# A change to a kernel

A Trainium2 kernel in raw Bass for eight cores. Each change is traced through the code before it is run; then its result is given, and at the end why.

## The inputs

The reference program's inputs, by name, type and shape, before any split over the cores:

~~~text
L0_attn_x: float32 [2, 1024, 128]
L0_attn_W_qkv: float32 [128, 384]
L0_attn_b_qkv: float32 [384]
L0_attn_W_proj: float32 [128, 128]
L0_attn_b_proj: float32 [128]
L0_ffn_gate_w: float32 [128, 16]
L0_ffn_gate_b: float32 [16]
L0_ffn_shared_wg: float32 [128, 64]
L0_ffn_shared_wu: float32 [128, 64]
L0_ffn_shared_wd: float32 [64, 128]
L0_ffn_experts_wg: float32 [16, 128, 64]
L0_ffn_experts_wu: float32 [16, 128, 64]
L0_ffn_experts_wd: float32 [16, 64, 128]
~~~

## The kernel

This version passes the check below. Parts that the changes do not touch are left out, as marked.

~~~python
from contextlib import ExitStack
import numpy as np
from concourse import mybir
F32 = mybir.dt.float32
F32R = mybir.dt.float32r
BF16 = mybir.dt.bfloat16
ALU = mybir.AluOpType
ACT = mybir.ActivationFunctionType
AX_X = mybir.AxisListType.X
CORES = 8
P = 128
B, T, C = 2, 1024, 128
H = 16
DH = C // H
E = 16
I = 64
NCH = E // 2
N = NCH + 1
EPS = 1e-5
SHARING = CORES // B
OWN = T // SHARING
NT = T // P
NI = OWN // P
SLAB = 512
NS = T // SLAB
TPS = SLAB // P
BANK = 512
# ... lines 28 to 39 stand in the diff
def slopes():
    start = 2.0 ** (-(2.0 ** -(np.log2(H) - 3)))
    return np.array([start * start ** i for i in range(H)], np.float32)
# ... lines 43 to 51 left out
def key_columns(core):
    pos = order_of(core)
    at = np.concatenate([pos[:SLAB], pos[:OWN], pos[SLAB:]])
# ... lines 55 to 57 left out
def key_column(p, s, i):
    if p == 1:
        return AGAIN + OWN + s * P
    return (AGAIN if s < NI and i == 0 else 0) + s * P
def positions(core):
    sl = slopes().astype(np.float64)
    pos = order_of(core)
    first = pos[:OWN].min()
# ... lines 66 to 82 stand in the diff
    d = np.abs(np.arange(P)[:, None] - np.arange(P)[None, :])
    table = -0.5 * sl[None, :, None] * d[:, None, :]
    sel = np.zeros((SEL, NCH, 2, I), bf)
# ... lines 86 to 93 left out
EARLY = {"identity": P, "gate_w": E, "gate_b": E}
# ... lines 95 to 97 left out
def lay_out(w):
    early = {"identity": np.eye(P, dtype=np.float32), "gate_w": w["gate_w"], "gate_b": np.tile(w["gate_b"], (P, 1))}
    late = {
        "w_q": w["W_qkv"][:, :C], "w_k": w["W_qkv"][:, C:2 * C], "w_v": w["W_qkv"][:, 2 * C:], "w_proj": w["W_proj"],
        "b_q": np.tile(w["b_qkv"][:C], (P, 1)), "b_k": w["b_qkv"][C:2 * C].reshape(C, 1),
        "b_v": np.tile(w["b_qkv"][2 * C:], (P, 1)), "b_proj": np.tile(w["b_proj"], (P, 1)),
# ... lines 104 to 114 left out
def columns(array, widths):
    views, at = [], 0
# ... lines 117 to 125 left out
DEPTH2 = 4
RING = 4
HID = 3
# ... lines 129 to 137 stand in the diff
    with ExitStack() as ctx:
        def sem(name):
            return ctx.enter_context(nc.semaphore(name))
        def sb(name, cols, dt=F32):
            return ctx.enter_context(nc.sbuf_tensor(name, [P, cols], dt))[:, :]
# ... lines 143 to 146 left out
        ident, gate_w, gate_b = columns(early, EARLY)
# ... lines 148 to 167 left out
        silu = [silu_all[:, k * SLAB:(k + 1) * SLAB] for k in range(HID)]
        hid = [hid_all[:, k * SLAB:(k + 1) * SLAB] for k in range(HID)]
        gated = [sb(f"gated{k}", SLAB) for k in range(2)]
        hid_parts = [[sb(f"hidden_{k}{c}", SLAB, F32R) for c in range(RING)] for k in ("high", "low")]
# ... lines 172 to 191 stand in the diff
        recip = sb("recip", NI * NG * GH).rearrange("p (g i j) -> p g i j", g=NG, i=NI)
        junk = silu_all[:, 0:2 * SLAB].rearrange("p (n t) -> p n t", n=2)
        y_sb = gated[0].rearrange("p (n t) -> p n t", n=2)
        y_first = hid_all[:, 0:NG * NI * GH * DV].rearrange("p (g i j k) -> p g i j k", g=NG, i=NI, j=GH)
# ... lines 196 to 200 left out
        ps = ctx.enter_context(nc.psum_tensor("psum", [P, 8 * BANK], F32))
        bank = [ps[:, b * BANK:(b + 1) * BANK] for b in range(8)]
        gate_ps, up_ps, wt_ps, aux_ps, shared_ps, out_ps = bank[0:2], bank[2:4], bank[4], bank[5], bank[6], bank[7]
        tile_ps, score_ps, acc_ps = bank[0:2], bank[2:4], (bank[4], bank[7])
        yt_ps, mx_ps = aux_ps[:, 0:NI * GH * JW], bank[6][:, 0:OWN]
# ... lines 206 to 208 left out
        early_s, late_s, select_s, ident_bf_s = sem("early"), sem("late"), sem("select"), sem("identity_bf_in")
        raw_s = [sem(f"raw_weights_{k}") for k in range(4)]
        rows_init_s, zeros_s = sem("rows_init"), sem("zeros")
# ... lines 212 to 216 left out
        v_zeros_s, v_more_zeros_s, v_ones_s = sem("v_zeros"), sem("v_more_zeros"), sem("v_ones")
        class Norm:
            def __init__(self, nth, nth_low, tile, tiles, bank_, turned, turned_low, loaded=None):
                self.nth, self.nth_low, self.tile, self.tiles, self.loaded = nth, nth_low, tile, tiles, loaded
                cols = slice(tiles.start * P, tiles.stop * P)
# ... lines 222 to 226 left out
        class Ffn:
            def __init__(self, name, ns, width, norms):
# ... lines 229 to 231 left out
                (self.logits_s, self.z_s, self.tanh_s, self.link_s, self.chosen_s, self.split_s, self.parts_s,
                 self.wt_ps_s, self.wt_s, self.gate_s, self.silu_s, self.up_s, self.gated_s, self.w_s, self.hid_s,
                 self.high_s, self.low_s, self.down_s, self.sum_s, self.turned_s, self.half_s, self.x_s) = (
                    sem(f"{name}_{k}") for k in (
# ... lines 236 to 240 left out
        norm1 = [Norm(s, s, s * TPS, tiles_of(s), (aux_ps, out_ps)[s], xT[0], xT[1], x_in_s[s]) for s in range(NS)]
        norm2 = [Norm(NS + s, None, NT + s * TPS, tiles_of(s), aux_ps, xT2, None) for s in range(NS)]
        norm3 = Norm(2 * NS, NS, 2 * NT, range(NI), aux_ps, xT[0], xT[1])
# ... lines 244 to 257 stand in the diff
        x_bias_s, proj_turned_s, proj_yt_s, proj_s, x_proj_s = (
            sem("x_bias"), sem("proj_turned"), sem("proj_yT"), sem("proj"), sem("x_proj"))
        store_s = sem("store")
        def piece(raw, w, at, size, rows=P):
            return raw, w[0][0:rows, at:at + size], w[1][0:rows, at:at + size]
        PIECES = [piece(raw_gu[:, 0:GU_FIRST], w_gu, 0, GU_FIRST), piece(raw_sd, w_dn, NCH * C, C, I),
                  piece(raw_dn, w_dn, 0, NCH * C), piece(raw_gu[:, GU_FIRST:], w_gu, GU_FIRST, GU - GU_FIRST)]
# ... lines 265 to 272 stand in the diff
            return up_ps[e % 2] if F is ffn1 else bank[e % DEPTH2][:, OWN:2 * OWN]
        def weights_of(F, e):
            return wt_ps if F is ffn1 else (wt_ps, aux_ps)[e % 2][:, 0:OWN]
# ... lines 276 to 289 left out
        def split_hidden(eng, F, n, done):
            rows = rows_of(n % N)
            eng.wait_ge(F.high_s, n + 1)
            eng.tensor_tensor(hid_parts[1][n % RING][rows, 0:F.width], hid[n % HID][rows, 0:F.width],
                              hid_parts[0][n % RING][rows, 0:F.width].bitcast(F32), ALU.subtract).then_inc(done, 1)
        with nc.Block() as block:
            @block.sync
            def _(sp):
                def load_decay(g):
                    at = g % DECAYS * GH
# ... lines 300 to 318 stand in the diff
                sp.dma_start(raw_gu[:, 0:GU_FIRST], d["gate_up"][:, 0:GU_FIRST]).then_inc(raw_s[0], 16)
                sp.dma_start(ident_bf, d["identity_bf"]).then_inc(ident_bf_s, 16)
                sp.dma_start(select[0:SEL], d["select"]).then_inc(select_s, 16)
                sp.dma_start(raw_sd, d["shared_down"]).then_inc(raw_s[1], 16)
                sp.dma_start(raw_dn, d["down"]).then_inc(raw_s[2], 16)
                sp.dma_start(raw_gu[:, GU_FIRST:], d["gate_up"][:, GU_FIRST:]).then_inc(raw_s[3], 16)
# ... lines 325 to 331 stand in the diff
                    load_decay(g)
                for g in range(NG):
                    load_group(0, g)
                for g in range(NG):
                    load_group(1, g)
                    if g < DECAYS:
                        sp.wait_ge(tile_free_s, (g + 1) * SLABS_TILES)
# ... lines 339 to 343 left out
            def _(pool):
# ... lines 345 to 360 left out
                def split_query():
                    q = q_all.rearrange("p (t c) -> p t c", c=COPIES)
                    pool.wait_ge(q_full_s, 1)
                    pool.wait_ge(rows_init_s, 32)
                    pool.tensor_copy(q[:, :, 0:3:2].bitcast(F32R),
                                     q_full.unsqueeze(2).to_broadcast([P, OWN, 2])).then_inc(q_high_s, 1)
                    pool.wait_ge(q_high_s, 1)
# ... lines 368 to 382 stand in the diff
                    pool.tensor_copy(high.bitcast(F32R), tops).then_inc(top_link_s, 1)
                    pool.wait_ge(top_link_s, G + 1)
                    pool.tensor_tensor(low, tops, high, ALU.subtract).then_inc(top_parts_s, 1)
# ... lines 386 to 396 stand in the diff
                    pool.memset(decay_all[:, n * quarter:(n + 1) * quarter], 0.0).then_inc(zeros_s, 1)
                def scale_first(g):
# ... lines 399 to 413 left out
                                   ALU.subtract).then_inc(gate_low_s, 1)
                inverse_deviation(norm1[1])
# ... lines 416 to 422 stand in the diff
                for n in range(NS * N - 1):
                    if n == 12:
                        inverse_deviation(norm2[0])
                        minus_mean(0)
                    split_hidden(pool, ffn1, n, ffn1.low_s)
                    if n == 4:
                        pool.wait_ge(v_zeros_s, 1)
                        pool.wait_ge(v_more_zeros_s, 1)
                        pool.memset(v_heads[:, :, :, DH:DV], 1.0).then_inc(v_ones_s, 1)
                    if n == 5:
                        pool.wait_ge(late_s, 16)
                        pool.tensor_scalar(b_q, b_q, SCALE, None, ALU.mult)
                        pool.tensor_scalar(w_q, w_q, SCALE, None, ALU.mult).then_inc(scaled_q_s, 1)
                    if n == 15:
# ... lines 437 to 462 stand in the diff
                        delta(G + 1 - NG)
                inverse_deviation(norm3)
                for n in range(N - 1):
                    split_hidden(pool, ffn2, n, ffn2.low_s)
            @block.scalar
            def _(act):
# ... lines 469 to 475 left out
                def normalise(s):
                    L = norm2[s]
# ... lines 478 to 489 left out
                def silu_of(F, n):
                    s, c = divmod(n, N)
                    rows = rows_of(c)
# ... lines 493 to 500 left out
                def hidden_high(F, n):
                    rows = rows_of(n % N)
# ... lines 503 to 505 left out
                    act.activation(hid_parts[0][n % RING][rows, 0:F.width], hid[n % HID][rows, 0:F.width],
                                   ACT.Copy).then_inc(F.high_s, 1)
                def sum_out(F, s):
                    act.wait_ge(F.down_s, (s + 1) * N)
                    if s > 0:
                        act.wait_ge(F.turned_s, s)
                    act.activation(out_sb[:, 0:F.width], out_ps[:, 0:F.width], ACT.Copy).then_inc(F.sum_s, 1)
                def keys_high(s):
# ... lines 514 to 535 stand in the diff
                        act.wait_ge(y_turned_s, G - 1)
                    act.activation(y_sb[:, G % 2], acc_ps[G % 2][:, 0:OWN], ACT.Copy).then_inc(y_s, 1)
                def factors(g):
                    act.wait_ge(delta_s, g + 1)
                    b = slice(g * SLABS_TILES, (g + 1) * SLABS_TILES)
                    act.activation(factor[:, b], factor[:, b], ACT.Exp).then_inc(factor_s, 1)
# ... lines 542 to 556 left out
                for n in range(NS * N):
# ... lines 558 to 565 left out
                    if n == 14:
                        turned(norm2[0])
# ... lines 568 to 575 stand in the diff
                maxima(0)
                keys_high(1)
# ... lines 578 to 586 stand in the diff
                sums(LAST - 1)
                act.activation(small[:, 1:2], small[:, 0:1], ACT.Silu)
                act.wait_ge(proj_turned_s, 1)
                act.activation(yT, gate_ps[0][:, 0:OWN], ACT.Copy).then_inc(proj_yt_s, 1)
# ... lines 591 to 601 left out
            def _(dve):
                def moments(L):
                    tile_stats(L)
                    mean_var(L)
                def tile_stats(L):
                    if L.loaded is not None:
                        dve.wait_ge(L.loaded, 16)
                    for n in L.tiles:
                        ins = dve.bn_stats(stats[:, 6 * n:6 * (n + 1)], x[:, n])
                    ins.then_inc(stats_s, 1)
                def mean_var(L):
                    dve.wait_ge(stats_s, L.nth + 1)
                    for n in L.tiles:
                        ins = dve.bn_aggr(mv[:, n], stats[:, 6 * n:6 * (n + 1)])
# ... lines 616 to 631 left out
                def route(F, s):
# ... lines 633 to 636 left out
                    for n in range(t.start, t.stop):
                        ins = dve.max(top8[:, n], sig[:, n, 0:E])
# ... lines 639 to 657 left out
                def hidden_of(F, n):
                    s, c = divmod(n, N)
                    rows, e = rows_of(c), n - s - 1
                    to = hid[n % HID][rows, 0:F.width]
# ... lines 662 to 679 left out
                def update(F, s):
                    dve.wait_ge(F.half_s, s + 1)
                    dve.wait_ge(F.turned_s, s + 1)
                    t = F.tiles[s]
                    dve.tensor_tensor(x[:, t], shared_ps[:, 0:F.width].rearrange("p (n c) -> p n c", n=F.tps), x[:, t],
                                      ALU.add).then_inc(F.x_s, 1)
                def keys_low(s):
                    high, low = k_parts
                    dve.wait_ge(k_high_s, s + 1)
                    dve.scalar_tensor_tensor(low, aux_ps, b_k, high, ALU.add,
                                             ALU.subtract).then_inc(k_low_s, 1)
                def query():
                    dve.wait_ge(q_ps_s, 1)
                    dve.wait_ge(scaled_q_s, 1)
# ... lines 694 to 703 stand in the diff
                    dve.tensor_tensor(
                        v_heads[:, s * TPS:(s + 1) * TPS, :, 0:DH],
                        aux_ps.rearrange("p (t h k) -> p t h k", t=TPS, h=H),
                        b_v.rearrange("p (h k) -> p h k", h=H).unsqueeze(1).to_broadcast([P, TPS, H, DH]),
                        ALU.add).then_inc(v_done_s, 1)
                def tile(b):
                    G, r = divmod(b, SLABS_TILES)
                    p, g = divmod(G, NG)
                    j, i = divmod(r, NI)
                    dve.wait_ge(tile_s, b + 1)
                    if p == 1:
                        dve.tensor_reduce(top[:, b:b + 1], tile_ps[b % 2], AX_X, ALU.max).then_inc(tile_free_s, 1)
                        return
                    if r == 0:
                        dve.wait_ge(decay_s[g % DECAYS], 16 * (g // DECAYS + 1))
                    if b >= 2:
                        dve.wait_ge(tile_free_s, b - 1)
# ... lines 721 to 731 stand in the diff
                    turned_ = yt_ps.rearrange("p (i j k) -> p i j k", i=NI, j=GH)[:, :, :, 0:DV]
                    if p == 0:
# ... lines 734 to 736 left out
                    dve.tensor_tensor(y_both[:, g % 2], turned_, y_first[:, g], ALU.add).then_inc(y_read_s, 1)
                    dve.wait_ge(y_read_s, G + 1)
                    dve.reciprocal(recip[:, g], y_both[:, g % 2, :, :, DH]).then_inc(recip_s, 1)
                    dve.wait_ge(recip_s, g + 1)
                    dve.tensor_tensor(
# ... lines 742 to 748 stand in the diff
                for L in norm1:
                    normalise(L)
# ... lines 751 to 761 left out
                for n in range(NS * N):
# ... lines 763 to 768 left out
                    if n == 11:
                        update(ffn1, 0)
                        dve.wait_ge(ffn1.x_s, 1)
                        moments(norm2[0])
                    if n == 15:
# ... lines 774 to 795 stand in the diff
                        dve.tensor_tensor(xs, xs, b_proj.unsqueeze(1).to_broadcast([P, NI, C]),
                                          ALU.add).then_inc(x_bias_s, 1)
                for G in range(LAST - 3, LAST):
# ... lines 799 to 801 left out
                dve.tensor_tensor(x[:, 0:NI], gate_ps[1][:, 0:OWN].rearrange("p (n c) -> p n c", n=NI), x[:, 0:NI],
                                  ALU.add).then_inc(x_proj_s, 1)
# ... lines 804 to 821 left out
            def _(pe):
                def turn(L):
                    for k, n in enumerate(L.tiles):
                        pe.wait_ge(xn_s, L.tile + k + 1)
                        ins = pe.transpose(L.ps[:, k * P:(k + 1) * P], x_n[:, n], ident)
                    ins.then_inc(xn_ps_s, 1)
                def logits(F, s):
                    pe.wait_ge(xt_low_s, F.norms[s].nth_low + 1)
                    to = logits_of(F, s)
                    for k in range(F.tps):
                        cols = slice((s * F.tps + k) * P, (s * F.tps + k + 1) * P)
                        pe.matmul(to[:, k].rearrange("p w e -> p (w e)"), xT[0][:, cols], w_gate, start=True,
                                  stop=False, skip_group_check=True)
                        ins = pe.matmul(to[:, k, 0], xT[1][:, cols], w_gate[:, 0:E], start=False, stop=True,
                                        skip_group_check=True)
                    ins.then_inc(F.logits_s, 1)
                def turn_weights(F, s):
# ... lines 839 to 841 left out
                    for n in range(F.tiles[s].start, F.tiles[s].stop):
                        ins = pe.transpose(aux_ps[0:3 * E].bitcast(BF16)[:, n * P:(n + 1) * P],
                                           wts_parts[:, n].rearrange("p k e -> p (k e)"), ident_bf)
                    ins.then_inc(F.wt_ps_s, 1)
                def product(F, out, at, s):
                    for k, (a, b) in enumerate(PARTS2):
                        ins = pe.matmul(out, w_gu[a][:, at:at + P], xT[b][:, F.cols[s]], start=(k == 0), stop=(k == 2))
# ... lines 849 to 887 left out
                def down(F, n):
# ... lines 889 to 895 left out
                    for k, (a, b) in enumerate(PARTS2):
# ... lines 897 to 900 left out
                        ins = pe.matmul(out_ps[:, 0:F.width], w_dn[a][rows, at:at + C],
# ... lines 902 to 904 left out
                def turn_sum(F, s):
# ... lines 906 to 911 left out
                    for k in range(F.tps):
                        ins = pe.transpose(shared_ps[:, k * P:(k + 1) * P], out_sb[:, k * P:(k + 1) * P], ident)
                    ins.then_inc(F.turned_s, 1)
                def keep_clock(bank_, times):
                    for _ in range(times):
                        pe.matmul(bank_, w_gu[0][:, 0:P], xT[0][:, T - SLAB:], start=True, stop=True)
# ... lines 918 to 937 left out
                def keys(s):
                    pe.matmul(aux_ps, w_k, xT2[:, s * SLAB:(s + 1) * SLAB], start=True, stop=True).then_inc(k_ps_s, 1)
                def query():
                    for i in range(NI):
                        ins = pe.matmul(shared_ps[:, i * P:(i + 1) * P], xT2[:, i * P:(i + 1) * P], w_q,
# ... lines 943 to 956 stand in the diff
                        ins = pe.matmul(aux_ps[:, n * P:(n + 1) * P], xT2[:, at:at + P], w_v, start=True, stop=True)
                    ins.then_inc(v_s, 1)
                def before(n):
                    if n == 11:
                        turn_sum(ffn1, 0)
                    if n == 14:
                        pe.wait_ge(ffn1.wt_s, NS)
                        turn(norm2[0])
# ... lines 965 to 973 stand in the diff
                        keys(0)
                        pe.wait_ge(ffn1.x_s, 1)
                        query()
                def tile(b):
                    G, r = divmod(b, SLABS_TILES)
                    p, g = divmod(G, NG)
# ... lines 980 to 1024 stand in the diff
                    p, g = divmod(G, NG)
                    if w == 0:
                        pe.wait_ge(v_done_s, 1)
                        pe.wait_ge(ffn1.hid_s, NS * N)
                    if G == 1 and s == 0:
                        pe.wait_ge(ffn1.sum_s, NS)
                    if p == 1 and g == 0 and s == 0:
                        pe.wait_ge(v_done_s, 2)
                    if p == 0 and s < NI:
                        pe.wait_ge(decayed_s, g * NI + s + 1)
                    else:
                        pe.wait_ge(exp_s, exps_of(w))
# ... lines 1037 to 1044 stand in the diff
                    pe.wait_ge(y_s, G + 1)
                    if G == 0:
                        pe.wait_ge(v_done_s, NS)
                    else:
                        pe.wait_ge(y_read_s, G)
                    for i in range(NI):
                        ins = pe.transpose(yt_ps[:, i * P:(i + 1) * P], y_sb[:, G % 2, i * P:(i + 1) * P], ident)
                    ins.then_inc(y_turned_s, 1)
# ... lines 1053 to 1064 left out
                pe.wait_ge(ident_bf_s, 16)
                pe.wait_ge(select_s, 16)
                gate_up(ffn1, 2)
# ... lines 1068 to 1109 stand in the diff
                keep_clock(score_ps[1], 4)
                pe.wait_ge(y_out_s, NG)
                for i in range(NI):
                    ins = pe.transpose(gate_ps[0][:, i * P:(i + 1) * P], y[:, i], ident)
                ins.then_inc(proj_turned_s, 1)
                pe.wait_ge(proj_yt_s, 1)
                for i in range(NI):
                    ins = pe.matmul(gate_ps[1][:, i * P:(i + 1) * P], yT[:, i * P:(i + 1) * P], w_proj,
# ... lines 1118 to 1145 left out
    for core in range(CORES):
# ... lines 1147 to 1153 left out
    for core in range(CORES):
        out[core // SHARING, order_of(core)[:OWN]] = r.results[core]["out_0_dram"]
    return out
~~~

## The check

Each version is built for the chip and then run in the instruction-level simulator with its race detector on. The run must end, and the outputs must be finite and agree with the reference within bounds. A version can fail by a data race, a semaphore race, a deadlock, NaN or inf, wrong values, a read of memory that it has not written, or a refusal by the build. The simulator fills memory that was never written with NaN and refuses most reads of bytes that still belong to an earlier tile.

## Change 1, to the kernel above

~~~diff
--- before.py
+++ after.py
@@ -28,12 +28,14 @@
 GH = 4
 NG = H // GH
 JW = 32
-VW = JW
+VW = 16
 DV = DH + 1
+VT = H * VW + JW - VW
 COPIES = 4
 STAGED = 2
 FIXED = COPIES - 1
 KEYS = T + OWN
+RAW = T + SLAB
 AGAIN = SLAB
 SEL = 96
 SCALE = float(DH) ** -0.5
@@ -66,17 +68,18 @@
     at, block = key_columns(core)
     mine = pos[block * P] // P
     coef = (at // P < mine) + 0.5 * (at // P == mine)
-    k_fixed = np.zeros((GH, DH, KEYS), np.float32)
+    staged = np.concatenate([np.arange(SLAB + OWN), np.arange(T, RAW)])
+    k_fixed = np.zeros((GH, DH, RAW), np.float32)
     k_fixed[:, 0:2] = -1
-    k_fixed[:, 2:4] = coef * (at - first)
-    k_fixed[:, 4:6] = coef
+    k_fixed[:, 2:4, staged] = coef * (at - first)
+    k_fixed[:, 4:6, staged] = coef
     since = (pos[:OWN] - first).reshape(NI, P).T
     q_all = np.zeros((P, NI, H, DH, COPIES), np.float32)
     for n, part in enumerate(two_parts(sl)):
         q_all[:, :, :, 2 + n, FIXED] = part
     for n, part in enumerate(two_parts(-sl * since[:, :, None])):
         q_all[:, :, :, 4 + n, FIXED] = part
-    return {"q_all": q_all.reshape(P, -1), "k_fixed": k_fixed.reshape(GH * DH, KEYS)}
+    return {"q_all": q_all.reshape(P, -1), "k_fixed": k_fixed.reshape(GH * DH, RAW)}
 def tables():
     bf = mybir.dt.np(BF16)
     sl = slopes().astype(np.float64)
@@ -129,9 +132,8 @@
 SLABS_TILES = GH * NI
 PAIR = 2
 UNITS = GH * TPS // PAIR
-LEAD = 13
-PV_LAG = 2
-SLOTS = 3
+LEAD = 16
+SLOTS = 4
 DECAYS = 2
 LAST = NS * NG
 def build_program(nc, d, x_in, x_out):
@@ -172,20 +174,21 @@
         out_sb = sb("out_sum", SLAB)
         xT2 = sb("xT2", T)
         k_parts = [sb(f"keys_{k}", SLAB) for k in ("high", "low")]
-        raw_rows = sb("raw_rows", STAGED * KEYS).rearrange("p (g t) -> p g t", g=STAGED)
+        raw_rows = sb("raw_rows", STAGED * RAW).rearrange("p (g t) -> p g t", g=STAGED)
         k_rows = sb("k_rows", NG * KEYS, F32R).rearrange("p (g t) -> p g t", g=NG)
         q_full = sb("q_full", OWN)
         q_all = sb("q_all", OWN * COPIES)
         q_blocks = q_all.rearrange("p (i g r) -> p i g r", i=NI, g=NG)
-        q_plain = sb("q_plain", NG * OWN, F32R).rearrange("p (g t) -> p g t", g=NG)
-        q_less_top = [sb(f"q_less_top{k}", OWN, F32R) for k in range(2)]
-        v = sb("v", NT * H * VW)
-        v_heads = v.rearrange("p (t h k) -> p t h k", t=NT, h=H)
+        q_heads = sb("q_heads", NG * GH * OWN, F32R).rearrange("p (g j t) -> p g j t", g=NG, j=GH)
+        q_turned = sb("q_turned", NG * OWN).rearrange("p (g t) -> p g t", g=NG)
+        v = sb("v", NT * VT)
+        v_tiles = v.rearrange("p (t k) -> p t k", t=NT)
+        v_heads = v_tiles[:, :, 0:H * VW].rearrange("p t (h k) -> p t h k", h=H)
         decay_all = sb("decay", DECAYS * GH * (P + SLAB))
         decay = decay_all.rearrange("p (h t) -> p h t", h=DECAYS * GH)
         decay_exp = sb("decay_exp", H * P).rearrange("p (h t) -> p h t", h=H)
-        probs_all = sb("probs", SLOTS * GH * PAIR * OWN)
-        probs = probs_all.rearrange("p (w j s t) -> p w j s t", w=SLOTS, j=GH, s=PAIR)
+        probs_all = sb("probs", SLOTS * GH * OWN)
+        probs = probs_all.rearrange("p (w j t) -> p w j t", w=SLOTS, j=GH)
         top = sb("top", LAST * SLABS_TILES)
         factor = sb("factor", NG * SLABS_TILES)
         y_both = sb("y_both", 2 * NI * GH * DV).rearrange("p (g i j k) -> p g i j k", g=2, i=NI, j=GH)
@@ -244,14 +247,15 @@
         ffn1, ffn2 = Ffn("ffn1", NS, SLAB, norm1), Ffn("ffn2", 1, OWN, [norm3])
         k_ps_s, k_high_s, k_low_s = sem("keys_psum"), sem("keys_high"), sem("keys_low")
         q_ps_s, q_full_s, q_high_s, q_low_s = sem("q_psum"), sem("q_done"), sem("q_high"), sem("q_low")
-        q_turned_s, q_plain_s = sem("q_turned"), [sem(f"q_plain_{k}") for k in range(2)]
+        q_zeros_s, q_turned_s, q_copied_s = sem("q_zeros"), sem("q_turned"), sem("q_copied")
+        first_act_s, first_dve_s, q_heads_s = sem("first_heads_act"), sem("first_heads_dve"), sem("q_heads")
         v_s, v_done_s = sem("v_psum"), sem("v_sbuf")
         shift_link_s, shift_s, scaled_q_s = sem("shift_link"), sem("shift"), sem("q_weights_scaled")
         rows_s = [[sem(f"rows_{s}_{g}") for g in range(NG)] for s in range(NS)]
         rows_done_s = [sem(f"rows_rounded_{s}") for s in range(NS)]
         tile_s, tile_free_s, merged_s = sem("tile"), sem("tile_free"), sem("merged")
         top_link_s, top_parts_s = sem("top_link"), sem("top_parts_done")
-        top_turned_s, top_rows_s = sem("top_turned"), sem("top_rows")
+        top_turned_s, top_copied_s, top_rows_s = sem("top_turned"), sem("top_copied"), sem("top_rows")
         score_s, exp_s, decayed_s, pv_s = sem("scores"), sem("exp"), sem("decayed"), sem("pv")
         y_s, y_turned_s, y_read_s, scaled_s = sem("y"), sem("y_turned"), sem("y_read"), sem("y_scaled")
         delta_s, factor_s, recip_s, y_out_s = sem("delta"), sem("factor_exp"), sem("recip_done"), sem("y_out")
@@ -265,8 +269,7 @@
         def rows_of_head(j):
             return slice(j * JW, (j + 1) * JW)
         def exps_of(w):
-            G, s = divmod(w, TPS)
-            return G * UNITS + (s // PAIR + 1) * GH
+            return PAIR * (w + 1)
         def gate_of(F, e):
             return gate_ps[e % 2] if F is ffn1 else bank[e % DEPTH2][:, 0:OWN]
         def up_of(F, e):
@@ -300,19 +303,18 @@
                     sp.dma_start(decay[:, at:at + GH, 2 * P:3 * P],
                                  d["decay"].rearrange("p (h t) -> p h t", h=H)[:, g * GH:(g + 1) * GH]
                                  ).then_inc(decay_s[g % DECAYS], 16)
-                def load_rows(s, g, copy, part, to, start, size):
-                    rows = raw_rows[copy::COPIES, g % STAGED, to:to + size]
-                    source = k_parts[part][g * JW:(g + 1) * JW, start:start + size]
-                    sp.dma_start(rows, source).then_inc(rows_s[s][g], 16)
+                def load_rows(s, g, copy, part):
+                    times = 2 if s == 0 else 1
+                    rows = raw_rows[copy::COPIES, g % STAGED, s * T:s * T + times * SLAB]
+                    source = k_parts[part][g * JW:(g + 1) * JW].unsqueeze(1).to_broadcast([JW, times, SLAB])
+                    sp.dma_start(rows.rearrange("p (n t) -> p n t", n=times), source).then_inc(rows_s[s][g], 16)
                 def load_group(s, g):
                     if g >= STAGED:
                         sp.wait_ge(rows_done_s[s], g - STAGED + 1)
                     for copy in range(FIXED):
                         part = 0 if copy < 2 else 1
                         sp.wait_ge((k_high_s, k_low_s)[part], s + 1)
-                        load_rows(s, g, copy, part, 0 if s == 0 else AGAIN + OWN, 0, SLAB)
-                        if s == 0:
-                            load_rows(s, g, copy, part, AGAIN, 0, OWN)
+                        load_rows(s, g, copy, part)
                 sp.dma_start(x[:, 0:TPS], x_in[:, 0:TPS]).then_inc(x_in_s[0], 16)
                 sp.dma_start(early, d["early"]).then_inc(early_s, 16)
                 sp.dma_start(x[:, TPS:], x_in[:, TPS:]).then_inc(x_in_s[1], 16)
@@ -325,7 +327,7 @@
                 sp.dma_start(late, d["late"]).then_inc(late_s, 16)
                 sp.dma_start(q_all, d["q_all"]).then_inc(rows_init_s, 16)
                 sp.dma_start(raw_rows[FIXED::COPIES],
-                             d["k_fixed"].unsqueeze(1).to_broadcast([GH * DH, STAGED, KEYS])).then_inc(rows_init_s, 16)
+                             d["k_fixed"].unsqueeze(1).to_broadcast([GH * DH, STAGED, RAW])).then_inc(rows_init_s, 16)
                 sp.dma_start(decay_exp, d["decay_exp"].rearrange("p (h t) -> p h t", h=H)).then_inc(decay_exp_s, 16)
                 sp.wait_ge(zeros_s, 4)
                 for g in range(DECAYS):
@@ -368,15 +370,30 @@
                     pool.tensor_tensor(q[:, :, 1], q_full, q[:, :, 0], ALU.subtract).then_inc(q_low_s, 1)
                 def round_rows(s, g):
                     cols = slice(0, SLAB + OWN) if s == 0 else slice(SLAB + OWN, KEYS)
+                    size = cols.stop - cols.start
                     pool.wait_ge(rows_init_s, 32)
-                    pool.wait_ge(rows_s[s][g], 16 * FIXED * (2 if s == 0 else 1))
-                    pool.tensor_copy(k_rows[:, g, cols], raw_rows[:, g % STAGED, cols]).then_inc(rows_done_s[s], 1)
+                    pool.wait_ge(rows_s[s][g], 16 * FIXED)
+                    pool.tensor_copy(k_rows[:, g, cols],
+                                     raw_rows[:, g % STAGED, s * T:s * T + size]).then_inc(rows_done_s[s], 1)
+                def heads_of(g, done, before):
+                    for j in range(GH):
+                        rows = rows_of_head(j)
+                        pool.wait_ge(done, before + j)
+                        pool.tensor_copy(q_heads[rows, g, j], q_turned[rows, g]).then_inc(done, 1)
+                def plain_heads(g):
+                    pool.wait_ge(q_copied_s, g)
+                    heads_of(g, q_heads_s, (g - 1) * GH)
+                    pool.wait_ge(q_heads_s, g * GH)
+                def heads_less_top(G):
+                    pool.wait_ge(top_copied_s, G + 1)
+                    heads_of(G % NG, top_rows_s, G * GH)
+                    pool.wait_ge(top_rows_s, (G + 1) * GH)
                 def split_maxima(G):
                     p, g = divmod(G, NG)
                     if p == 0:
                         pool.wait_ge(tile_free_s, (G + 1) * SLABS_TILES)
                     else:
-                        pool.wait_ge(merged_s, 2 * (G - NG) + 2)
+                        pool.wait_ge(merged_s, G - NG + 1)
                     heads = q_blocks[:, :, g].rearrange("p i (j r) -> p i j r", j=GH)
                     high, low = heads[:, :, :, FIXED], heads[:, :, :, COPIES + FIXED]
                     tops = top[:, G * SLABS_TILES:(G + 1) * SLABS_TILES].rearrange("p (j i) -> p i j", j=GH)
@@ -386,11 +403,11 @@
                 def own_tile(g, s):
                     w = g * TPS + s
                     pool.wait_ge(exp_s, exps_of(w))
-                    block_ = probs[:, w // PAIR % SLOTS, :, s, s * P:(s + 1) * P]
+                    block_ = probs[:, w % SLOTS, :, s * P:(s + 1) * P]
                     pool.tensor_tensor(block_, block_, decay_exp[:, g * GH:(g + 1) * GH], ALU.mult).then_inc(decayed_s, 1)
                 def delta(g):
                     b0, b1 = (slice(n * SLABS_TILES, (n + 1) * SLABS_TILES) for n in (g, NG + g))
-                    pool.wait_ge(merged_s, 2 * g + 2)
+                    pool.wait_ge(merged_s, g + 1)
                     pool.tensor_tensor(factor[:, b0], top[:, b0], top[:, b1], ALU.subtract).then_inc(delta_s, 1)
                 def zeros(n):
                     quarter = DECAYS * GH * (P + SLAB) // 4
@@ -416,7 +433,7 @@
                 weights_low(0)
                 weights_low(1)
                 zeros(3)
-                half = NT * H * VW // 2
+                half = NT * VT // 2
                 pool.memset(v[:, half:], 0.0).then_inc(v_more_zeros_s, 1)
                 split_weights(pool, ffn1, 0)
                 weights_low(2)
@@ -437,26 +454,36 @@
                         split_query()
                     if n == 4:
                         split_weights(pool, ffn1, 1)
+                    if n in (6, 7, 8, 9):
+                        pool.memset(q_heads[:, n - 6].bitcast(F32), 0.0).then_inc(q_zeros_s, 1)
+                pool.wait_ge(q_zeros_s, NG)
                 round_rows(0, 0)
                 round_rows(0, 1)
+                plain_heads(1)
                 inverse_deviation(norm2[1])
                 minus_mean(1)
+                round_rows(0, 2)
+                plain_heads(2)
                 pool.wait_ge(decay_exp_s, 16)
-                round_rows(0, 2)
                 split_maxima(0)
+                heads_less_top(0)
+                plain_heads(3)
                 for G in range(LAST):
                     p, g = divmod(G, NG)
                     if p == 0:
                         own_tile(g, 0)
+                    if G + 1 < LAST:
+                        split_maxima(G + 1)
+                    if p == 0:
                         own_tile(g, 1)
+                    if G + 1 < LAST:
+                        heads_less_top(G + 1)
                     if G == 0:
                         round_rows(0, 3)
                     elif G < NG:
                         round_rows(1, G - 1)
                     elif G == NG:
                         round_rows(1, NG - 1)
-                    if G + 1 < LAST:
-                        split_maxima(G + 1)
                     if p == 1:
                         scale_first(g)
                     if G + 1 >= NG and G + 1 < LAST:
@@ -514,22 +541,35 @@
                     act.wait_ge(k_ps_s, s + 1)
                     if s > 0:
                         for g in range(NG):
-                            act.wait_ge(rows_s[0][g], 16 * FIXED * 2)
+                            act.wait_ge(rows_s[0][g], 16 * FIXED)
                     act.activation(k_parts[0].bitcast(F32R), aux_ps, ACT.Identity, bias=b_k).then_inc(k_high_s, 1)
-                def plain_query(half):
-                    act.wait_ge(q_turned_s, half + 1)
-                    act.activation(q_plain[:, 2 * half:2 * half + 2], gate_ps[half].rearrange("p (g t) -> p g t", g=2),
-                                   ACT.Copy).then_inc(q_plain_s[half], 1)
+                def first_heads():
+                    act.wait_ge(q_zeros_s, NG)
+                    act.wait_ge(q_turned_s, 1)
+                    for j in range(2):
+                        rows = rows_of_head(j)
+                        act.activation(q_heads[rows, 0, j], score_ps[0][rows, 0:OWN], ACT.Copy).then_inc(first_act_s, 1)
+                def query_out(g):
+                    act.wait_ge(q_turned_s, g // 2 + 1)
+                    act.wait_ge(first_dve_s, 2)
+                    act.activation(q_turned[:, g], score_ps[g // 2][:, g % 2 * OWN:(g % 2 + 1) * OWN],
+                                   ACT.Copy).then_inc(q_copied_s, 1)
                 def maxima(G):
                     act.wait_ge(top_turned_s, G + 1)
-                    act.activation(q_less_top[G % 2], mx_ps, ACT.Copy).then_inc(top_rows_s, 1)
+                    if G == 0:
+                        act.wait_ge(q_heads_s, 2 * GH)
+                    elif G < NG:
+                        act.wait_ge(q_heads_s, G * GH)
+                    else:
+                        act.wait_ge(top_rows_s, (G - NG + 1) * GH)
+                    act.activation(q_turned[:, G % NG], mx_ps, ACT.Copy).then_inc(top_copied_s, 1)
                 def exp(u):
-                    w, j = divmod(u, GH)
+                    w, pair = divmod(u, PAIR)
                     if w >= SLOTS:
-                        act.wait_ge(pv_s, PAIR * (w - SLOTS + 1))
+                        act.wait_ge(pv_s, w - SLOTS + 1)
                     act.wait_ge(score_s, u + 1)
-                    act.activation(probs[:, w % SLOTS, j],
-                                   score_ps[u % 2].rearrange("p (s t) -> p s t", s=PAIR), ACT.Exp).then_inc(exp_s, 1)
+                    act.activation(probs[:, w % SLOTS, 2 * pair:2 * pair + 2],
+                                   score_ps[u % 2].rearrange("p (j t) -> p j t", j=2), ACT.Exp).then_inc(exp_s, 1)
                 def sums(G):
                     act.wait_ge(pv_s, (G + 1) * TPS)
                     if G >= 2:
@@ -568,8 +608,11 @@
                     hidden_high(ffn1, n)
                     if n == 14:
                         keys_high(0)
-                plain_query(0)
+                first_heads()
                 sum_out(ffn1, 1)
+                query_out(1)
+                query_out(2)
+                query_out(3)
                 act.activation(small[:, 1:2], small[:, 0:1], ACT.Exp)
                 normalise(1)
                 turned(norm2[1])
@@ -578,9 +621,9 @@
                 for G in range(LAST):
                     for k in range(UNITS):
                         exp(G * UNITS + k)
-                        if k == 3 and G > 0:
+                        if k == 4 and G > 0:
                             sums(G - 1)
-                        if k == 6 and G + 1 < LAST:
+                        if k == 5 and G + 1 < LAST:
                             maxima(G + 1)
                         if k == 1 and G >= NG:
                             factors(G - NG)
@@ -694,10 +737,12 @@
                     dve.tensor_tensor(q_full.rearrange("p (i c) -> p i c", i=NI),
                                       shared_ps[:, 0:OWN].rearrange("p (i c) -> p i c", i=NI),
                                       b_q.unsqueeze(1).to_broadcast([P, NI, C]), ALU.add).then_inc(q_full_s, 1)
-                def plain_query(half):
-                    dve.wait_ge(q_turned_s, half + 1)
-                    dve.tensor_copy(q_plain[:, 2 * half:2 * half + 2], gate_ps[half].rearrange("p (g t) -> p g t", g=2)
-                                    ).then_inc(q_plain_s[half], 1)
+                def first_heads():
+                    dve.wait_ge(q_zeros_s, NG)
+                    dve.wait_ge(q_turned_s, 1)
+                    for j in range(2, GH):
+                        rows = rows_of_head(j)
+                        dve.tensor_copy(q_heads[rows, 0, j], score_ps[0][rows, 0:OWN]).then_inc(first_dve_s, 1)
                 def values(s):
                     dve.wait_ge(v_s, s + 1)
                     dve.wait_ge(v_ones_s, 1)
@@ -721,11 +766,11 @@
                     table = decay[:, g % DECAYS * GH + j, i * P:i * P + SLAB]
                     dve.tensor_tensor_reduce(junk[:, b % 2], tile_ps[b % 2], table, 1.0, -3.0e38, ALU.add, ALU.max,
                                              top[:, b:b + 1]).then_inc(tile_free_s, 1)
-                def merge(hh):
-                    half = SLABS_TILES // 2
-                    b0, b1 = slice((hh - 2 * NG) * half, (hh - 2 * NG + 1) * half), slice(hh * half, (hh + 1) * half)
+                def merge(G):
+                    b0, b1 = (slice(n * SLABS_TILES, (n + 1) * SLABS_TILES) for n in (G - NG, G))
                     dve.wait_ge(tile_free_s, b1.stop)
-                    dve.tensor_tensor(top[:, b1], top[:, b1], top[:, b0], ALU.max).then_inc(merged_s, 1)
+                    dve.scalar_tensor_tensor(top[:, b1], top[:, b1], 0.0, top[:, b0],
+                                             ALU.max, ALU.add).then_inc(merged_s, 1)
                 def sums_of(G):
                     p, g = divmod(G, NG)
                     dve.wait_ge(y_turned_s, G + 1)
@@ -742,7 +787,7 @@
                         y[:, :, g * GH * DH:(g + 1) * GH * DH].rearrange("p i (j k) -> p i j k", j=GH),
                         y_both[:, g % 2, :, :, 0:DH], recip[:, g].unsqueeze(3).to_broadcast([P, NI, GH, DH]),
                         ALU.mult).then_inc(y_out_s, 1)
-                dve.memset(v[:, 0:NT * H * VW // 2], 0.0).then_inc(v_zeros_s, 1)
+                dve.memset(v[:, 0:NT * VT // 2], 0.0).then_inc(v_zeros_s, 1)
                 dve.memset(wT, 0.0).then_inc(wt_zero_s, 1)
                 for L in norm1:
                     moments(L)
@@ -774,22 +819,24 @@
                         keys_low(0)
                         query()
                 split_hidden(dve, ffn1, NS * N - 1, last_hidden_low_s)
-                dve.wait_ge(late_s, 16)
-                values(0)
-                plain_query(1)
-                update(ffn1, 1)
-                dve.wait_ge(ffn1.x_s, 2)
-                moments(norm2[1])
+                first_heads()
                 for b in range(LAST * SLABS_TILES):
                     tile(b)
-                    if b == 7:
+                    if b == 1:
+                        dve.wait_ge(late_s, 16)
+                        values(0)
+                    if b == 3:
+                        update(ffn1, 1)
+                        dve.wait_ge(ffn1.x_s, 2)
+                        moments(norm2[1])
+                    if b == 11:
                         keys_low(1)
-                    if b == 14:
+                    if b == 16:
                         values(1)
                     G, r = divmod(b, SLABS_TILES)
-                    if G >= NG and (r + 1) % (SLABS_TILES // 2) == 0:
-                        merge(2 * G + r // (SLABS_TILES // 2))
-                    if r == 4 and G >= 3:
+                    if G >= NG and r == SLABS_TILES - 1:
+                        merge(G)
+                    if r == SLABS_TILES - 1 and G >= 3:
                         sums_of(G - 3)
                     if b == NG * SLABS_TILES + 2:
                         xs = x[:, 0:NI]
@@ -943,14 +990,17 @@
                                         start=True, stop=True)
                     ins.then_inc(q_ps_s, 1)
                 def turn_query(n):
-                    if n == NS * N - 1:
+                    if n == NS * N - 2:
                         pe.wait_ge(q_low_s, 1)
-                        pe.wait_ge(ffn1.silu_s, NS * N)
+                        pe.wait_ge(ffn1.gated_s, NS * NCH)
                         for half in range(2):
                             for k in range(2 * NI):
                                 g, i = 2 * half + k // NI, k % NI
-                                ins = pe.transpose(gate_ps[half][:, k * P:(k + 1) * P], q_blocks[:, i, g], ident)
+                                ins = pe.transpose(score_ps[half][:, k * P:(k + 1) * P], q_blocks[:, i, g], ident)
                             ins.then_inc(q_turned_s, 1)
+                    else:
+                        pe.wait_ge(k_low_s, 1)
+                        values(0)
                 def values(s):
                     for n in range(TPS):
                         at = (s * TPS + n) * P
@@ -965,9 +1015,6 @@
                 def beside(n):
                     if n == 6:
                         turn_weights(ffn1, 1)
-                    if n == 17:
-                        pe.wait_ge(k_low_s, 1)
-                        values(0)
                     if n == 14:
                         pe.wait_ge(scaled_q_s, 1)
                         pe.wait_ge(xt_s, norm2[0].nth + 1)
@@ -980,45 +1027,50 @@
                     j, i = divmod(r, NI)
                     if r == 0:
                         pe.wait_ge(rows_done_s[p], g + 1)
-                    if b < 2:
-                        pe.wait_ge(q_plain_s[0], 1)
-                        pe.wait_ge(q_plain_s[1], 1)
-                    else:
+                    if b == 0:
+                        pe.wait_ge(ffn1.silu_s, NS * N)
+                    if b < 2 * NI:
+                        pe.wait_ge(first_act_s, j + 1)
+                    elif G == 0:
+                        pe.wait_ge(first_dve_s, j - 1)
+                    elif p == 0:
+                        pe.wait_ge(q_heads_s, (g - 1) * GH + j + 1)
+                    if b >= 2:
                         pe.wait_ge(tile_free_s, b - 1)
                     at = key_column(1, 0, i) if p == 1 else OWN if i == 0 else 0
-                    pe.matmul(tile_ps[b % 2], q_plain[rows_of_head(j), g, i * P:(i + 1) * P],
-                              k_rows[rows_of_head(j), g, at:at + SLAB], start=True, stop=True).then_inc(tile_s, 1)
+                    pe.matmul(tile_ps[b % 2], q_heads[:, g, j, i * P:(i + 1) * P],
+                              k_rows[:, g, at:at + SLAB], start=True, stop=True).then_inc(tile_s, 1)
                 def turn_maxima(G):
                     if G == 0:
                         pe.wait_ge(ffn1.x_s, NS)
                     else:
-                        pe.wait_ge(top_rows_s, G)
+                        pe.wait_ge(top_copied_s, G)
                     pe.wait_ge(top_parts_s, G + 1)
                     for i in range(NI):
                         ins = pe.transpose(mx_ps[:, i * P:(i + 1) * P], q_blocks[:, i, G % NG], ident)
                     ins.then_inc(top_turned_s, 1)
                 def scores(u):
-                    w, j = divmod(u, GH)
-                    G, pair = divmod(w, TPS // PAIR)
+                    w, pair = divmod(u, PAIR)
+                    G, s = divmod(w, TPS)
                     p, g = divmod(G, NG)
-                    rows = rows_of_head(j)
-                    if u < 2:
-                        pe.wait_ge(ffn1.gated_s, NS * NCH)
+                    heads = slice(2 * pair, 2 * pair + 2)
+                    if u == 0:
+                        pe.wait_ge(first_dve_s, 2)
+                        pe.wait_ge(q_copied_s, NG - 1)
+                    elif u >= 2:
+                        pe.wait_ge(exp_s, u - 1)
+                    if s == 0:
+                        pe.wait_ge(top_rows_s, G * GH + 2 * pair + 2)
+                    if p == 0 and s < NI:
+                        to = score_ps[u % 2].rearrange("p (j t) -> p j t", j=2)
+                        for i in range(NI):
+                            at, cols = key_column(p, s, i), slice(i * P, (i + 1) * P)
+                            ins = pe.matmul(to[:, :, cols], k_rows[:, g, at:at + P], q_heads[:, g, heads, cols],
+                                            start=True, stop=True)
                     else:
-                        pe.wait_ge(exp_s, u - 1)
-                    if u % UNITS == 0:
-                        pe.wait_ge(top_rows_s, G + 1)
-                    for k in range(PAIR):
-                        s = PAIR * pair + k
-                        to = score_ps[u % 2][:, k * OWN:(k + 1) * OWN]
-                        if p == 0 and s < NI:
-                            for i in range(NI):
-                                at = key_column(p, s, i)
-                                ins = pe.matmul(to[:, i * P:(i + 1) * P], k_rows[rows, g, at:at + P],
-                                                q_less_top[G % 2][rows, i * P:(i + 1) * P], start=True, stop=True)
-                        else:
-                            at = key_column(p, s, 0)
-                            ins = pe.matmul(to, k_rows[rows, g, at:at + P], q_less_top[G % 2][rows], start=True, stop=True)
+                        at = key_column(p, s, 0)
+                        ins = pe.matmul(score_ps[u % 2], k_rows[:, g, at:at + P],
+                                        q_heads[:, g, heads].rearrange("p j t -> p (j t)"), start=True, stop=True)
                     ins.then_inc(score_s, 1)
                 def pv(w):
                     G, s = divmod(w, TPS)
@@ -1037,8 +1089,9 @@
                     if s == 0 and G >= 2:
                         pe.wait_ge(y_s, G - 1)
                     for j in range(GH):
-                        ins = pe.matmul(acc_ps[G % 2][j * JW:(j + 1) * JW, 0:OWN], v_heads[:, p * TPS + s, g * GH + j],
-                                        probs[:, w // PAIR % SLOTS, j, s % PAIR], start=(s == 0), stop=(s == TPS - 1),
+                        at = (g * GH + j) * VW
+                        ins = pe.matmul(acc_ps[G % 2][j * JW:(j + 1) * JW, 0:OWN], v_tiles[:, p * TPS + s, at:at + JW],
+                                        probs[:, w % SLOTS, j], start=(s == 0), stop=(s == TPS - 1),
                                         skip_group_check=True)
                     ins.then_inc(pv_s, 1)
                 def turn_sums(G):
@@ -1068,42 +1121,42 @@
                 pe.wait_ge(ffn1.z_s, NS)
                 turn_weights(ffn1, 0)
                 chunks(ffn1, before, beside, turn_query)
+                pe.wait_ge(ffn1.hid_s, NS * N)
+                tile(0)
+                tile(1)
                 turn_sum(ffn1, 1)
-                pe.wait_ge(ffn1.gated_s, NS * NCH)
-                keep_clock(score_ps[1], 2)
-                for b in range(6):
+                for b in range(2, 9):
                     tile(b)
-                    if b > 0:
-                        keep_clock(acc_ps[1], 1)
+                    keep_clock(acc_ps[0], 1)
                 pe.wait_ge(v_done_s, 1)
                 turn(norm2[1])
-                tile(6)
-                tile(7)
-                keep_clock(acc_ps[1], 1)
+                tile(9)
                 pe.wait_ge(xt_s, norm2[1].nth + 1)
                 keys(1)
-                tile(8)
                 turn_maxima(0)
-                tile(9)
-                done = 10
+                for b in range(10, 13):
+                    tile(b)
+                    keep_clock(acc_ps[0], 1)
+                done = 13
                 for G in range(LAST):
                     for k in range(UNITS):
                         u = G * UNITS + k
                         scores(u)
-                        ahead = min(u + LEAD + 1, 10 + 3 * u // 2, LAST * SLABS_TILES)
+                        ahead = min(u + LEAD + 1, 14 + 3 * u // 2, LAST * SLABS_TILES)
                         for b in range(done, ahead):
                             tile(b)
                         done = max(done, ahead)
                         if u == 3:
                             pe.wait_ge(k_low_s, NS)
                             values(1)
-                        if k % 2 == 1 and u // 2 >= PV_LAG:
-                            pv(u // 2 - PV_LAG)
-                        if k == 6 and G + 1 < LAST:
+                        if k % 4 == 3 and u > 3:
+                            pv(u // 2 - 3)
+                            pv(u // 2 - 2)
+                        if k == 4 and G + 1 < LAST:
                             turn_maxima(G + 1)
-                        if k == 5 and G > 0:
+                        if k == 6 and G > 0:
                             turn_sums(G - 1)
-                for w in range(LAST * TPS - PV_LAG, LAST * TPS):
+                for w in range(LAST * TPS - 2, LAST * TPS):
                     pv(w)
                 turn_sums(LAST - 1)
                 pe.wait_ge(exp_s, LAST * UNITS)
~~~

### Trace

1. Hunks in order.
 - Constants: VW 16, VT, RAW, LEAD 16, SLOTS 4; PV_LAG goes.
 - positions: k_fixed is RAW wide, filled at `staged`.
 - Buffers: raw_rows widens; q_plain and q_less_top give way to q_heads and q_turned; v is packed; probs becomes [4 slots, GH, OWN].
 - Semaphores: q_zeros, q_copied, first_act, first_dve, q_heads and top_copied are new; q_plain goes.
 - exps_of becomes 2(w+1).
 - SP: one broadcast DMA per copy.
 - Pool: heads_of, plain_heads, heads_less_top, zeroing of q_heads, new order in the G loop.
 - ACT: first_heads, query_out, maxima, exp by head pairs.
 - DVE: first_heads, merge with max 0 and add, new places for values, update, keys_low and sums_of.
 - PE: turn_query at n=16 into banks 2 and 3, 128-row tiles and scores, 32-wide v slices, new pv and tile schedule.

2. Numbers: SHARING=4, OWN=256, NI=2, NT=8, TPS=4, DH=8, DV=9, SLABS_TILES=8, UNITS=8, KEYS=1280, RAW=1536, NS·N=18, LAST=8. DV=9 fits VW=16.

3. Are staged columns right? For s=0 the DMA fills raw columns 0..1023 with the slab twice; round_rows takes 0..767, so 512..767 repeat keys 0..255, matching AGAIN=512. For s=1 it fills 1024..1535 and rounds them to 768..1279. `staged` is 0..767 then 1024..1535, 1280 indices, the length of coef. The wait is 16·3=48 for three DMAs. Slot reuse waits rows_done_s. Indices agree.

4. Space: raw_rows +2048 B, q_heads +16384, q_turned replaces q_plain, q_less_top −2048, v from 16384 to 8704 (−7680), probs from 24576 to 16384 (−8192). Net +512 B per partition; the total is not printed.

5. A 128-row contraction needs every row finite. k_rows: three copies of 32 rows plus the fixed rows cover all 128 partitions. q_heads: Pool zeroes g=0..3 at n=6..9; ACT and DVE wait `q_zeros_s, NG`, and Pool waits it before plain_heads. Head j then writes only its own 32 rows. No NaN can multiply a zero.

6. Is the memset through `.bitcast(F32)` of an F32R tensor legal? Zero is exact in either format, and the values beside it are written as F32R. Whether the builder objects to the view, the Trainium skill does not say; this remains a residual risk.

7. turn_query writes banks 2 and 3. `pe.wait_ge(ffn1.gated_s, NS * NCH)` covers all 16 reads of up_ps. Its place inside chunks is omitted, as are the weight matmuls around it: whether DVE can reach gated 17 while PE sits at n=16 rests on those lines. Likewise the `else` branch is sound only if the callback runs for the last two n; the old condition on n=17 is compatible with that. Neither is guessed at as a fault.

8. ACT reads score_ps[0] partitions 0..63 and DVE reads 64..127 at once. Does that collide? The PSUM page sets the collision unit at bank × 32-partition quadrant, and these are disjoint. query_out(1) reads the whole bank 2, after `first_dve_s, 2`. PE may be writing bank 3 meanwhile, another bank. scores(0) waits first_dve 2 and q_copied 3; ACT's own earlier reads precede its third copy.

9. Tile waits. b=0,1: j=0, first_act 1; b=2,3: first_act 2; b=4,5: first_dve 1; b=6,7: first_dve 2; b=8: q_heads 1; b=16: q_heads 5. Pool increments q_heads by 4 per group in order. tile(0) waits all silus, so banks 0 and 1 are free, and hid_s 18 precedes it, so keep_clock may write bank 4.

10. q_heads now holds plain queries, then queries less the maximum. Can Pool overwrite too soon? heads_less_top(G), p=0, follows split_maxima's `tile_free_s, (G+1)*8`: tiles of g are done. For p=1 it follows merged_s G−3, after tiles of group G; those were issued behind scores of group G−4 on PE, and MATMULs complete in order. Do p=1 tiles see the less-top version? Tile 32 issues at u=16, after scores(1) waited top_rows 4; tile 56 issues at u=40, after scores(25) waited 16. So the reduction gives top1−top0, and merge computes max(·,0)+top0, the joint maximum. delta and the second split use that value. The algebra holds.

11. q_turned reuse: maxima(1) waits q_heads 4, maxima(3) waits 12, and maxima(4) waits top_rows 4, each the last reader of that slice. mx_ps reuse waits top_copied G.

12. Startup for deadlock. PE: tiles 0,1, turn_sum, tiles 2..8. DVE at b=1 takes values(0), issued in chunks; at b=3 update needs turned 2, already issued. Tile 8 needs plain_heads(1), which Pool does before inverse_deviation. Pool reaches split_maxima(0) with eight tiles free. ACT does maxima(0), then keys_high(1), which needs rows_s[0][3]; SP needs only rows_done 2. DVE's keys_low(1) at b=11 then proceeds. Tile 16 at u=2 wants tile_free 15; DVE's decay reload for it needs load_group(1,0), served by k_low 2. values(1) goes out at u=3 after tile 17, which needs tile_free 16, available before DVE's values(1). No cycle.

13. Steady loop. At u=8G+4 at least 8G+16 tiles are issued (G=0: ahead 20), so split_maxima(G+1) can finish before turn_maxima. Pool runs own_tile(g,0) first, needing exp 8G+2. round_rows(0,3) follows maxima(1) at exp 5, before tile 24 at u=8. round_rows(1,0) follows maxima(2) at exp 13, before tile 32 at u=16; (1,2) follows exp 29 against u=32; (1,3) follows exp 37 against u=40. DVE sums_of(0) after b=31 needs turn_sums(0) at u=14, and PE needs DVE past it only for tile 34 at u=18.

14. pv: u=7 gives 0,1; u=11 gives 2,3; u=63 gives 28,29; the tail gives 30,31. exp(8) needs pv 1, exp(12) needs pv 3, issued at u=11. sums(G−1) after exp 8G+4 needs pv 4G, issued at u=8G+3; turn_sums is at 8G+6. pv(1) needs decayed 2, held behind split_maxima(1) with 16 tiles, issued by u=2. exps_of(31)=64 equals the exp count.

15. v slices: `at:at + JW` reads a head's 16 columns plus the next 16; the last head ends at 272=VT, inside zeroed padding. The halves of 1088 are four whole tiles, so values(1) does not touch what p=0 reads. Extra output rows are finite, and only 0:DV is used.

16. Scores: strided `to[:, :, cols]` is [128,2,128], matching q_heads[:, g, heads, cols]. The second start in a bank clears bits only, and its columns are disjoint, so the first values stay. The 512-column form fills one bank.

17. Weighing: no printed line yields a fault. The riskiest new access is the p=1 tile read of q_heads without its own wait, closed by scores' `top_rows_s, G * GH + 2 * pair + 2` earlier on PE. Left over are the F32 memset view, which could be a build refusal, and the hidden order in chunks around gated 16, which could hang. The forecast is a pass.

Verdict before the run: it passes the check (chance of passing: 77 in 100).

### Result

The version passed the check. It also gave the right result on a Trainium2 chip.

## Why change 1 passed

A near version failed with a data race:

~~~text
PsumBankConflict: PSUM bank conflict (core 0): DVE READ(psum) and the earlier Activation READ(psum) both use PSUM bank 2, partitions 64-95, and nothing orders them: the earlier instruction is Activation instruction #58 and engine DVE is only synchronized with Activation instructions through #57.
Prior Instruction I-550 : ACT Activation wait:S[q_turned]>=1 out=[dt.float32@q_turned_set+256:[[1024, 128], [1, 256]]] in=[dt.float32@psum_set+1280:[[4096, 128], [1, 256]], 0, 1, 0] func=ActivationFunctionType.Copy  update:S[q_copied]++1
[cut]
~~~

From that version to this one (the hunks that bear on the fault; 3 others are left out):

~~~diff
--- before.py
+++ after.py
@@ -549,4 +552,5 @@
                 def query_out(g):
                     act.wait_ge(q_turned_s, g // 2 + 1)
+                    act.wait_ge(first_dve_s, 2)
                     act.activation(q_turned[:, g], score_ps[g // 2][:, g % 2 * OWN:(g % 2 + 1) * OWN],
                                    ACT.Copy).then_inc(q_copied_s, 1)
@@ -736,5 +740,5 @@
                 def first_heads():
                     dve.wait_ge(q_zeros_s, NG)
-                    dve.wait_ge(first_act_s, 2)
+                    dve.wait_ge(q_turned_s, 1)
                     for j in range(2, GH):
                         rows = rows_of_head(j)
~~~

The most fragile place is PSUM bank 2, `score_ps[0]`, which holds the first turned queries. ACT's `first_heads` reads partitions 0 to 63 and DVE's reads 64 to 127. After `dve.wait_ge(q_turned_s, 1)` they may overlap in time, because the PSUM page sets the collision unit at bank × 32-partition quadrant.

`query_out(1)` is different: it copies columns 256 to 511 of the same bank on all 128 partitions. Other columns do not help, since two reads in one bank × quadrant collide as well. `act.wait_ge(first_dve_s, 2)` holds this copy until both DVE copies are complete.

The near version lacked that wait. Its DVE copies waited `first_act_s` for 2, which orders them after ACT's two head copies only. The message agrees: DVE is synchronized through Activation #57, and #58 is the unordered one. The printed prior instruction reads `psum_set+1280`, which is bank 2 from column 256, and writes `q_turned_set+256`, so it is `query_out(1)`. The DVE side, partitions 64-95, is likely the j=2 copy.

PE's next write to bank 2 is held in `scores(0)` by `first_dve_s, 2` and `q_copied_s, NG - 1`, which is 3.

The trace in hindsight. The forecast was right. Step 8 decided it: it separated the quadrants of the ACT and DVE head copies and closed the all-partition copy with `first_dve_s, 2`, the line the near version lacked. Its words "reads the whole bank 2" are false: `query_out(1)` reads only columns 256 to 511 of that bank, on all 128 partitions. The conclusion holds, because the collision unit is the bank × quadrant, whatever the columns.

Step 7 is false in "whether DVE can reach gated 17": NS·NCH = 2·8 = 16, so the wait needs 16 and the trace's own step 17 says 16. Its worry about the order inside `chunks`, and its reading of the `else` branch, rested on left-out lines; the pass settles both for the simulator, and the chip run gave the right result.

Step 6 left the F32 memset view open; the build accepted it. The space sum (+512 B), the tile and pv schedules and the merge algebra recount correctly.

To carry over. When a change splits the readers of one PSUM bank over ACT and DVE, list each read's bank and 32-partition quadrants, and check that any later read spanning all partitions waits for the other engine's completion count, even when its columns differ.
